# A change to a kernel

A Trainium2 kernel in raw Bass. Each change is traced through the code before it is run; then its result is given, and at the end why.

## The inputs

From the reference program:

~~~python
kernel_name = 'mk_conv_seq_d4_conv_nchw512_r2_d8dd5d'
~~~

The reference program's inputs, by name, type and shape:

~~~text
x: float32 [16, 256, 32, 32]
L0_conv_Wq: float32 [128, 256]
L0_conv_bq: float32 [128]
L0_conv_Wk: float32 [128, 256]
L0_conv_bk: float32 [128]
L0_conv_Wv: float32 [128, 256]
L0_conv_bv: float32 [128]
L0_conv_Wr: float32 [256, 128]
L0_conv_br: float32 [256]
L0_conv_gamma: float32 [256]
L0_conv_beta: float32 [256]
L0_conv_running_mean: float32 [256]
L0_conv_running_var: float32 [256]
L1_conv_gn_scale: float32 [256]
L1_conv_gn_bias: float32 [256]
L1_conv_w_qkv: float32 [768, 256]
L1_conv_b_qkv: float32 [768]
L1_conv_w_proj: float32 [256, 256]
L1_conv_b_proj: float32 [256]
L2_conv_norm1_w: float32 [256]
L2_conv_norm1_b: float32 [256]
L2_conv_kv_w: float32 [512, 256]
L2_conv_kv_b: float32 [512]
L2_conv_norm2_w: float32 [256]
L2_conv_norm2_b: float32 [256]
L2_conv_out_w: float32 [256, 256]
L2_conv_out_b: float32 [256]
L3_conv_bias: float32 [256]
L3_conv_up_filter: float32 [12]
L3_conv_down_filter: float32 [12]
~~~

## The kernel

This version passes the check below. Parts that the changes do not touch are left out, as marked.

~~~python
from contextlib import ExitStack
import concourse.bass as bass
from concourse import mybir
ALU = mybir.AluOpType
ACT = mybir.ActivationFunctionType
AX_X = mybir.AxisListType.X
F32 = mybir.dt.float32
F32R = mybir.dt.float32r
B, C, H, W = 16, 256, 32, 32
P = 128
CT = C // P
N = H * W
HALF = N // 2
NT = N // P
CR = C // 2
Q4 = 4
HEADS, DH = 8, 32
GROUPS4 = HEADS // Q4
UNITS = GROUPS4 * 2
STACK = 3 * DH
EPS = 1e-5
UPH = 2 * H
TAPS = 12
ROOT2 = float(2.0 ** 0.5)
SLOPE = 0.2
VEC = {}
for _name, _n in (("bq", 1), ("bk", 1), ("bv", 1), ("br", CT), ("gamma", CT), ("beta", CT), ("mean", CT), ("var", CT),
                  ("gn1_scale", CT), ("gn1_bias", CT), ("b_qk", 2 * GROUPS4), ("b_proj", CT),
                  ("gn2_scale", CT), ("gn2_bias", CT), ("gn3_scale", CT), ("gn3_bias", CT), ("b_out", CT), ("b_fir", CT)):
    VEC[_name] = (sum(n for _, n in VEC.values()), _n)
NVEC = sum(n for _, n in VEC.values())
LEAD = 2
STEPS = UNITS * NT
SIDE = {
    1: ["q1a"], 2: ["q1b"], 3: ["proj0a", "proj0b", "proj1a"], 5: ["stats2a", "proj1b", "stats2b", "k1a", "k1b"],
    6: ["norm2a", "v1a"], 7: ["norm2b", "v1b"], 8: ["kv0"], 9: ["kv1"], 10: ["copy_x"], 11: ["kv2"], 12: ["kv3"],
    13: ["turn1", "kv4", "kv5", "rmax0", "l0qa"], 14: ["kv6", "rows1"], 15: ["kv7", "qe0", "l0qb", "kmax0"],
    16: ["l0ka", "kmax1"], 17: ["rmax1", "l0kb", "kmaxT"], 18: ["kmaxS"], 19: ["flipq", "flipk", "l0va", "l0vb"],
    20: ["flipv"], 21: ["corr0", "qe1", "corr1", "ksub0", "soft0a", "soft0b", "ksub1", "kexp0", "soft1", "kexp1"],
    22: ["qn0", "ctx0a", "ctx0b"], 24: ["soft2a"], 25: ["soft2b", "av0"], 26: ["qn1"], 27: ["av1", "y0a", "y0b"],
    28: ["y0t", "ctx1a", "turn2"], 29: ["ctx1b", "wr0a"], 30: ["qT0a"], 31: ["qT0b", "wr0b"], 32: ["qT1a"],
    33: ["stats1a", "qT1b", "wr1a"], 34: ["wr1b", "o20a", "o20b", "stats1b"], 35: ["stats3a", "o21a"],
    36: ["rows2", "norm1a"], 37: ["norm1b", "o21b"], 38: ["stats3b", "q0a", "q0b"], 39: ["norm3a", "k0a"],
    40: ["norm3b", "k0b", "gelu", "v0a"], 41: ["v0b", "z0a"], 42: ["z0b"], 44: ["zt0", "turn3", "z1a", "z1b"],
    45: ["wu00"], 46: ["wu01"], 47: ["hu00", "rows3"], 48: ["leaky00", "hu01"], 49: ["hu02", "leaky01", "zt1"],
    50: ["hu03", "leaky02"], 51: ["leaky03", "hd00a", "hd00b"], 52: ["hd01a"], 53: ["hd01b"], 54: ["wd0a", "wd0b"],
    55: ["wu10"], 56: ["wu11"], 57: ["hu10"], 58: ["leaky10", "hu11"], 59: ["leaky11", "hd10a"], 60: ["hu12"],
    61: ["turn4", "hu13", "leaky12", "rows4"], 62: ["leaky13", "hd10b", "hd11a", "hd11b"], 63: ["wd1a", "wd1b"],
}
BANK = {
    "q0a": 7, "q0b": 6, "k0a": 6, "k0b": 7, "q1a": 6, "q1b": 7, "k1a": 6, "k1b": 7, "v0a": 6, "v0b": 7, "v1a": 7,
    "v1b": 6, "proj0a": 6, "o20a": 6, "wr0a": 6, "qT0a": 7, "z0a": 6, "proj0b": 7, "o20b": 7, "wr0b": 7, "qT0b": 6,
    "z0b": 7, "hd00a": 6, "hd00b": 7, "hd01a": 6, "hd01b": 7, "proj1a": 6, "o21a": 6, "wr1a": 6, "qT1a": 6, "z1a": 7,
    "proj1b": 7, "o21b": 6, "wr1b": 7, "qT1b": 7, "z1b": 6, "hd10a": 6, "hd10b": 6, "hd11a": 7, "hd11b": 6, "l0qa": 6,
    "l0qb": 7, "l0ka": 6, "l0kb": 7, "l0va": 6, "l0vb": 7, "corr0": 6, "av0": 7, "corr1": 7, "av1": 6, "kv0": 7,
    "kv1": 6, "kv2": 7, "kv3": 6, "kv4": 6, "kv5": 7, "kv6": 7, "kv7": 6, "kmaxT": 6, "kmaxS": 7, "norm1a": 7,
    "norm2a": 6, "norm3a": 7, "turn1": 7, "turn2": 6, "turn3": 6, "turn4": 6, "ctx0": 6, "ctx1": 7,
}
TAIL = (
# ... lines 60 to 67 left out
TAIL_BANK = {
# ... lines 69 to 74 left out
}
def bank_of(name, i):
    return TAIL_BANK[name] if i == B - 1 else BANK.get(name, 6)
OF_B = ("q1a", "q1b", "k1a", "k1b", "v1a", "v1b", "turn", "rows")
OF_J = ("l0", "flip", "corr", "soft", "av", "y0", "wr", "stats1", "norm1", "q0", "k0", "v0")
FIRST = [name for names in SIDE.values() for name in names if name.startswith(OF_J)]
def beside(n, i, j):
    for name in SIDE.get(n, ()):
        if name == "copy_x" or name.startswith(OF_B) or (i is not None and not name.startswith(OF_J)) \
                or (j is not None and name.startswith(OF_J)):
            yield name
START = 1
class Signal:
    def __init__(self, sem, per_image, size=1):
        self.sem, self.per_image, self.size = sem, per_image, size
    def __call__(self, image, k):
        image, away = image if isinstance(image, tuple) else (image, 0)
        return image * (self.per_image * self.size) + ((away * self.per_image + k) * self.size + START)
def number(image):
    return image[0] + image[1] if isinstance(image, tuple) else image
def chain_kernel(nc, x, weights, vectors, rows, filters, consts, recd, out):
    with ExitStack() as ctx:
        def sb(name, shape, dt=F32, over=None):
            return (over or ctx).enter_context(nc.sbuf_tensor(name, shape, dt))
        looped = []
        def signal(name, per_image, size=1):
            made = Signal(ctx.enter_context(nc.semaphore(name)), per_image, size)
            if per_image:
                looped.append(made)
            return made
        ps = ctx.enter_context(nc.psum_tensor("ps", [P, 8, HALF], F32))
        wq0 = sb("wq0", [P, CT, 3 * CR])
        wr0 = sb("wr0", [P, C])
        wqk1 = sb("wqk1", [P, CT, 4 * P])
        wv1 = sb("wv1", [P, CT, C])
        wp1 = sb("wp1", [P, CT, C])
        wkv2 = sb("wkv2", [P, CT, 2 * C])
        wo2 = sb("wo2", [P, CT, C])
        vec = sb("vec", [P, NVEC])
        rowc = sb("rowc", [P, 3 * C])
        ident = sb("ident", [P, P])
        avg8 = sb("avg8", [P, P])
        avg16 = sb("avg16", [P, P])
        up_m = sb("up_m", [P, P])
        dn_m = sb("dn_m", [P, UPH])
        inv0 = sb("inv0", [P, CT])
        add0 = sb("add0", [P, CT])
        minus_half = sb("minus_half", [P, CT])
        b_z = sb("b_z", [P, CT])
        xb = sb("xb", [P, CT, N])
        xa = sb("xa", [P, CT, N])
        st6 = sb("st6", [P, 3, CT, 2, 6])
        mv = sb("mv", [P, 3, CT, 2])
        sq = sb("sq", [P, 3, CT])
        gm = sb("gm", [P, 3, CT, 2])
        gsq = sb("gsq", [P, 3, CT])
        gve = sb("gve", [P, 3, CT])
        rstd = sb("rstd", [P, 3, CT])
        ga = sb("ga", [P, 3, CT])
        gma = sb("gma", [P, 3, CT])
        gb = sb("gb", [P, 3, CT])
        spare = sb("spare", [P, 1])
        xn1 = sb("xn1", [P, CT, N])
        ks = sb("ks", [P, HEADS, N], F32R)
        qs = sb("qs", [P, UNITS, Q4, HALF], F32R)
        vo = sb("vo", [P, NT, HEADS, DH])
        mxh = sb("mxh", [P, 4 * Q4, 2])
        sumh = sb("sumh", [P, 2, 4 * Q4, 2])
        apart = sb("apart", [P, 4 * Q4, 2])
        rsum = sb("rsum", [P, 4 * Q4])
        stat = sb("stat", [P, 2, 4 * Q4])
        srow = sb("srow", [8 * Q4, P])
        prob = sb("prob", [P, 2, Q4, HALF])
        recs = sb("recs", [P, HALF])
        att1 = sb("att1", [P, GROUPS4, N])
        with ExitStack() as own:
            hi1 = sb("hi1", [P, 2, N], F32R, over=own)
            lo1 = sb("lo1", [P, 2, N], F32R, over=own)
        qT0 = sb("qT0", [P, H, 32])
        kT0 = sb("kT0", [P, H, 32])
        vT0 = sb("vT0", [P, W, 32])
        mx0 = sb("mx0", [P, 32])
        sum0 = sb("sum0", [P, 32])
        sb("region_end", [P, 192 + 3 * C])
        cmx = sb("cmx", [P, C])
        ctx2 = sb("ctx2", [P, CT, C])
        slots0 = xn1
        e0, pT0 = (slots0[:, m, :].rearrange("p (c n) -> p c n", n=32) for m in range(2))
        y0 = e0
        yc0 = qT0
        xn2 = sb("xn2", [P, CT, N])
        o3 = xn2
        rmx = sb("rmx", [P, NT])
        qsum = sb("qsum", [P, NT])
        qrec = sb("qrec", [P, NT])
        cmc = sb("cmc", [P, CT])
        crec = sb("crec", [P, CT])
        u2 = sb("u2", [P, 2, 2, 2, HALF])
        k2 = sb("k2", [P, NT, C])
        qe = sb("qe", [P, NT, C])
        with ExitStack() as own:
            v2 = sb("v2", [P, NT, C + 1], over=own)
        t1 = sb("t1", [P, CT, N])
        sb("v2_end", [P, NT])
        qc = k2[:, :, :].rearrange("p t c -> p (t c)").rearrange("p (a n) -> p a n", a=CT)
        o2 = qe[:, :, :].rearrange("p t c -> p (t c)").rearrange("p (a n) -> p a n", a=CT)
        zs = qc
        d1 = qc
        u1 = o2
        def v(name, i=0):
            at = VEC[name][0]
            return vec[:, at + i:at + i + 1]
        def vv(name):
            at, n = VEC[name]
            return vec[:, at:at + n]
        def both(at):
            return ps[:, at:at + 2, :].rearrange("p a n -> p (a n)")
        def gn_ps(n, i):
            return ps[:, bank_of(f"norm{n + 1}a", i) if n else BANK["norm1a"], 0:2 * CT].rearrange("p (c s) -> p c s", s=2)
        early_in = signal("early_in", 0)
        started = signal("started", 0)
        consts_in = signal("consts_in", 0)
        prep_v = signal("prep_v", 0)
        prep_p = signal("prep_p", 0)
        x_in = signal("x_in", 2, 16)
        xa_in = signal("xa_in", 1, 16)
        l0_mm = signal("l0_mm", 6)
# ... lines 202 to 266 left out
        t1_ok = signal("t1_ok", CT)
# ... lines 268 to 277 left out
        early = [(wq0, weights["wq0"]), (vec, vectors), (ident, consts["ident"])]
        loads = [(wr0, weights["wr0"]), (avg8, consts["avg8"]), (wqk1, weights["wqk1"]), (rowc, rows),
                 (wv1, weights["wv1"]), (wp1, weights["wp1"]), (wkv2, weights["wkv2"]), (wo2, weights["wo2"]),
                 (avg16, consts["avg16"]), (up_m, filters["up_m"]), (dn_m, filters["dn_m"])]
        PREP_V = 5
        PREP_P = 5
        MAX_BANKS = (2, 3, 5)
        def periods(eng, first, period, last):
            first()
            period(0, None, 1)
            with eng.Fori(1, B - 1) as b:
                period((b, 0), (b, -1), (b, 1))
            period(B - 1, B - 2, None)
            last(B - 1)
        def copied(eng, n, *images):
            if n % 4 or not isinstance(images[0], tuple):
                return images
            register = eng.alloc_register(f"image_at_step{n}")
            eng.reg_mov(register, images[0][0])
            copy = eng.snap(register, min_val=1, max_val=B - 2)
            return [(copy, away) for _, away in images]
        def turn_at(n):
            return (n - 1) // NT + 1 if n % NT == NT - LEAD else None
        block = ctx.enter_context(nc.Block())
        @block.sync
        def _(sp):
            def load(j):
                for ct in range(CT):
                    sp.dma_start(xb[:, ct, :], x[number(j), ct * P:(ct + 1) * P, :]).then_inc(x_in.sem, 16)
            def copy_x(b, i, j):
                if i is not None:
                    sp.wait_ge(xn2_ok.sem, xn2_ok(i, 2))
                sp.dma_start(xa[:, :, :], xb[:, :, :]).then_inc(xa_in.sem, 16)
                if j is not None:
                    sp.wait_ge(xa_in.sem, xa_in(b, 1))
                    load(j)
            def stack(b, before, g, part):
# ... lines 315 to 318 left out
                for h in range(Q4):
                    for r, of in enumerate(((hi1, lo1, hi1), (hi1, hi1, lo1))[part]):
                        at = slice(DH * r, DH * r + DH)
                        src = of[DH * h:DH * h + DH, part, :]
                        if part:
                            sp.dma_start(ks[at, g * Q4 + h, :].bitcast(F32), src.bitcast(F32))\
                              .then_inc(stack_ok[g].sem, 16)
                        else:
                            sp.dma_start(qs[at, 2 * g:2 * g + 2, h, :].bitcast(F32),
                                         src.bitcast(F32).rearrange("p (a n) -> p a n", a=2))\
                              .then_inc(stack_ok[g].sem, 16)
            def rows_in(b, u):
                sp.wait_ge(row_ok.sem, row_ok(b, u + 1))
                sp.dma_start(qs[STACK:STACK + 1, u % UNITS, :, :].bitcast(F32), srow[0:4 * Q4, :])\
                    .then_inc(row_in.sem, 16)
            def reciprocals_out(b, t):
                sp.wait_ge(row_ok.sem, row_ok(b, t + 1))
                sp.wait_ge(recs_in.sem, recs_in(b, t - 1))
                sp.dma_start(recd.rearrange("h (t n) -> (h t) n", n=P), srow[4 * Q4:8 * Q4, :])\
                    .then_inc(recd_in.sem, 16)
            def reciprocals_in(b, t):
                sp.wait_ge(recd_in.sem, recd_in(b, t))
                sp.dma_start(recs[:, :], recd.unsqueeze(1).to_broadcast([Q4, DH, HALF])).then_inc(recs_in.sem, 16)
            def store(i, ct):
                sp.wait_ge(o3_ok.sem, o3_ok(i, ct + 1))
                sp.dma_start(out[number(i), ct * P:(ct + 1) * P, :], o3[:, ct, :]).then_inc(stored.sem, 16)
            def side(name, b, i, j):
                if name == "copy_x":
                    copy_x(b, i, j)
                elif name in ("q1b", "k1b"):
                    stack(b, i, 1, int(name == "k1b"))
                elif name in ("q0b", "k0b"):
                    stack(j, b, 0, int(name == "k0b"))
                elif name in ("wd0b", "wd1b"):
                    store(i, int(name[2]))
                elif name.startswith("turn"):
                    t = int(name[4])
                    reciprocals_out(b, t)
                    if t < UNITS or j is not None:
                        rows_in(b, t)
                elif name.startswith("rows"):
                    reciprocals_in(b, int(name[4]))
            def first():
                load(0)
                for dst, src in early:
                    sp.dma_start(dst[tuple(slice(None) for _ in dst.shape)], src).then_inc(early_in.sem, 16)
                for made in looped:
                    sp.sem_inc(made.sem, START)
                sp.sem_inc(started.sem, 1)
                for dst, src in loads:
                    sp.dma_start(dst[tuple(slice(None) for _ in dst.shape)], src).then_inc(consts_in.sem, 16)
                for name in FIRST:
                    if name != "k0b":
                        side(name, None, None, 0)
                rows_in(0, 0)
            def period(b, i, j):
                for n in range(STEPS):
                    b, i, j = copied(sp, n, b, i, j)
                    for name in [*beside(2 * n, i, j), *beside(2 * n + 1, i, j)]:
                        side(name, b, i, j)
            def last(i):
                for name in TAIL:
                    side(name, None, i, None)
# ... lines 382 to 396 left out
            def side(name, b, i, j):
                if name in ("norm1a", "norm2a", "norm3a"):
                    n = int(name[4]) - 1
                    pool.wait_ge(gn_v[n].sem, gn_v[n](j if n == 0 else i, 10 if n == 0 else 9))
                    pool.tensor_tensor(rstd[:, n, :], gve[:, n, :], minus_half[:, :], ALU.pow).then_inc(gn_p[n].sem, 1)
            def first():
                for name in FIRST:
                    side(name, None, None, 0)
            def period(b, i, j):
                for n in range(STEPS):
                    b, i, j = copied(pool, n, b, i, j)
                    for name in [*beside(2 * n, i, j), *beside(2 * n + 1, i, j)]:
                        side(name, b, i, j)
            def last(i):
                for name in TAIL:
                    side(name, None, i, None)
            periods(pool, first, period, last)
        @block.vector
        def _(dve):
            def prepare():
# ... lines 417 to 419 left out
                def prepared(ins):
                    nonlocal done
                    done += 1
                    ins.then_inc(prep_v.sem, 1)
                prepared(dve.tensor_scalar(up_m[:, :], up_m[:, :], 2.0, None, ALU.mult))
                prepared(dve.tensor_scalar(dn_m[:, :], dn_m[:, :], ROOT2 ** 0.5, None, ALU.mult))
                dve.tensor_tensor(b_z[:, :], vv("b_out"), vv("b_fir"), ALU.add)
                dve.tensor_scalar(wqk1[:, :, :], wqk1[:, :, :], float(DH) ** -0.25, None, ALU.mult)
# ... lines 428 to 438 left out
            def stepper(n, i, k):
                def step(ins):
                    nonlocal k
                    k += 1
                    ins.then_inc(gn_v[n].sem, 1)
                def last():
                    dve.wait_ge(gn_v[n].sem, gn_v[n](i, k))
                return step, last
            def stats(n, i, src, ct):
                step, last = stepper(n, i, ct)
                for half in range(2):
                    ins = dve.bn_stats(st6[:, n, ct, half, :], src[:, ct, half * HALF:(half + 1) * HALF])
                step(ins)
                if ct < CT - 1:
                    return
                last()
                dve.memset(spare[:, :], 0.0)
# ... lines 456 to 474 left out
            def factors(n, i, scale, bias):
# ... lines 476 to 485 left out
                last()
            def apply_norm(n, dst, src, ok):
                for ct in range(CT):
                    dve.tensor_scalar(dst[:, ct, :], src[:, ct, :], ga[:, n, ct:ct + 1], gb[:, n, ct:ct + 1],
                                      ALU.mult, ALU.add).then_inc(ok.sem, 1)
            def turn(j, m):
                dst, pattern = ((qT0, "p (h w) -> p h w"), (kT0, "p (h w) -> p h w"), (vT0, "p (h w) -> p w h"))[m]
                dve.wait_ge(l0_sb.sem, l0_sb(j, 2 * m + 2))
                dve.transpose(dst[:, :, :], slots0[:, m % 2, :].rearrange(pattern, h=H)).then_inc(tr0.sem, 1)
            def less_max(j, half, bank):
                at = slice(16 * half, 16 * half + 16)
                scores = ps[:, bank, :].rearrange("p (c j) -> p c j", j=32)
                dve.wait_ge(corr0.sem, corr0(j, half + 1))
# ... lines 499 to 503 left out
            def weights_turned0(j):
                dve.wait_ge(exp0.sem, exp0(j, 1))
                dve.transpose(pT0, e0).then_inc(pT0_ok.sem, 1)
            def weights_summed0(j):
                dve.tensor_reduce(sum0[:, :], e0, AX_X, ALU.add).then_inc(sum0_ok.sem, 1)
                dve.wait_ge(sum0_ok.sem, sum0_ok(j, 1))
                dve.reciprocal(sum0[:, :], sum0[:, :]).then_inc(sum0_ok.sem, 1)
            def result0(j, half, bank):
                at = slice(16 * half, 16 * half + 16)
                dve.wait_ge(sum0_ok.sem, sum0_ok(j, 2))
                dve.wait_ge(av0.sem, av0(j, half + 1))
                dve.tensor_tensor(y0[:, at, :], ps[:, bank, :].rearrange("p (c n) -> p c n", n=32),
                                  sum0[:, at].unsqueeze(2).to_broadcast([P, 16, 32]), ALU.mult).then_inc(y0_ok.sem, 1)
            def result_turned0(j):
                dve.wait_ge(y0_ok.sem, y0_ok(j, 2))
                dve.transpose(yc0[:, :, :].rearrange("p h w -> p w h"),
                              y0.rearrange("p c w -> p w c")).then_inc(yc0_ok.sem, 1)
            def residual0(j, ct, hf, bank):
                at = slice(hf * HALF, (hf + 1) * HALF)
                dve.wait_ge(wr_mm.sem, wr_mm(j, 2 * ct + hf + 1))
                dve.scalar_tensor_tensor(out=xb[:, ct, at], in0=ps[:, bank, :], scalar=inv0[:, ct:ct + 1],
                                         in1=xb[:, ct, at], op0=ALU.mult, op1=ALU.add).then_inc(res0.sem, 1)
            def low(b, g, part, hf, bank):
                k = 2 * g + part
                at = slice(hf * HALF, (hf + 1) * HALF)
                dve.wait_ge(hi1_ok.sem, hi1_ok(b, 2 * k + hf + 1))
                dve.scalar_tensor_tensor(out=lo1[:, part, at], in0=ps[:, bank, :], scalar=v("b_qk", k),
                                         in1=hi1[:, part, at].bitcast(F32), op0=ALU.add, op1=ALU.subtract)\
                    .then_inc(lo1_ok.sem, 1)
            def values_in(b, g, m, bank):
                dve.wait_ge(v1_mm.sem, v1_mm(b, 2 * g + m + 1))
                dve.tensor_tensor(vo[:, 4 * m:4 * m + 4, g * Q4:(g + 1) * Q4, 0:DH],
                                  ps[:, bank, :].rearrange("p (s h d) -> p s h d", s=4, d=DH),
                                  rowc[:, g * P:(g + 1) * P].rearrange("p (s h d) -> p s h d", s=1, d=DH)
                                  .to_broadcast([P, 4, Q4, DH]), ALU.add).then_inc(v1_ok.sem, 1)
            def max_steps(b, m, pair):
                k = 4 * (2 * (m % 2) + pair) + m % NT // 2
                for e in range(2):
                    at = Q4 * m + 2 * pair + e
                    dve.wait_ge(max_mm.sem, max_mm(b, at + 1))
                    dve.tensor_reduce(mxh[:, k, e:e + 1], ps[:, MAX_BANKS[at % 3], :], AX_X, ALU.max,
                                      negate=True).then_inc(max_ok.sem, 1)
            def maxima_joined(b, t):
                dve.wait_ge(max_ok.sem, max_ok(b, Q4 * NT * (t + 1)))
                dve.wait_ge(row_mm.sem, row_mm(b, t))
                dve.tensor_tensor(stat[:, 0, :].bitcast(F32R), mxh[:, :, 0], mxh[:, :, 1], ALU.min).then_inc(join_v.sem, 1)
                dve.wait_ge(join_v.sem, join_v(b, 2 * t + 1))
                dve.tensor_tensor(apart[:, :, :], stat[:, 0, :].unsqueeze(2).to_broadcast([P, 4 * Q4, 2]), mxh[:, :, :],
                                  ALU.subtract).then_inc(join_v.sem, 1)
                dve.wait_ge(join_v.sem, join_v(b, 2 * t + 2))
# ... lines 554 to 569 left out
            def normalise(b, u):
                g, th = u // 2, u % 2
                dve.wait_ge(av_mm.sem, av_mm(b, (u + 1) * NT))
                dve.wait_ge(recs_in.sem, recs_in(b, u + 1))
                dve.tensor_tensor(att1[:, g, th * HALF:(th + 1) * HALF], ps[:, 4, :], recs[:, :],
                                  ALU.mult).then_inc(att_ok.sem, 1)
            def residual1(i, ct, hf, bank):
                at = slice(hf * HALF, (hf + 1) * HALF)
                dve.wait_ge(proj_mm.sem, proj_mm(i, 2 * ct + hf + 1))
                dve.wait_ge(xa_in.sem, xa_in(i, 1))
                dve.scalar_tensor_tensor(out=xa[:, ct, at], in0=ps[:, bank, :], scalar=v("b_proj", ct),
                                         in1=xa[:, ct, at], op0=ALU.add, op1=ALU.add).then_inc(x2_ok.sem, 1)
            def kv_in(i, t):
                if t == 0:
                    dve.memset(v2[:, :, C:C + 1], 1.0).then_inc(ones2.sem, 1)
                bank = bank_of(f"kv{t}", i)
                dve.wait_ge(kv_mm.sem, kv_mm(i, t + 1))
                dve.tensor_tensor(k2[:, t, :], ps[:, bank, 0:C], rowc[:, C:2 * C], ALU.add).then_inc(kv_ok.sem, 1)
                dve.tensor_tensor(v2[:, t, 0:C], ps[:, bank, C:2 * C], rowc[:, 2 * C:3 * C], ALU.add).then_inc(kv_ok.sem, 1)
            def k_maxima(i, m):
                if m == 0:
                    dve.wait_ge(kv_ok.sem, kv_ok(i, 2 * NT))
                dve.tensor_reduce(cmx[:, m * P:(m + 1) * P], k2[:, :, m * P:(m + 1) * P].rearrange("p t d -> p d t"),
                                  AX_X, ALU.max).then_inc(cmx_ok.sem, 1)
            def q_maxima(i, m):
                dve.wait_ge(kv_ok.sem, kv_ok(i, NT * m + NT))
                at = slice(4 * m, 4 * m + 4)
                dve.tensor_reduce(rmx[:, at], k2[:, at, :], AX_X, ALU.max, negate=True).then_inc(rmx_ok.sem, 1)
            def k_maxima_joined(i):
                dve.wait_ge(cmt_mm.sem, cmt_mm(i, 1))
                dve.tensor_reduce(cmc[:, :], ps[:, bank_of("kmaxT", i), 0:C].rearrange("p (a n) -> p a n", a=CT), AX_X, ALU.max)\
                    .then_inc(cmc_ok.sem, 1)
            def spread_in(i):
                dve.wait_ge(cmb_mm.sem, cmb_mm(i, 1))
                dve.tensor_copy(cmx[:, :], ps[:, bank_of("kmaxS", i), 0:C]).then_inc(cmb_ok.sem, 1)
            def k_less_max(i, m):
                at = slice(4 * m, 4 * m + 4)
                dve.wait_ge(cmb_ok.sem, cmb_ok(i, 1))
                dve.wait_ge(qe_ok.sem, qe_ok(i, 4 * m + 4))
                dve.tensor_tensor(k2[:, at, :], k2[:, at, :], cmx[:, :].unsqueeze(1).to_broadcast([P, 4, C]),
                                  ALU.subtract).then_inc(ksub.sem, 1)
# ... lines 611 to 618 left out
            def context_in(i, ct):
                dve.wait_ge(ctx_mm.sem, ctx_mm(i, ct + 1))
                dve.reciprocal(crec[:, ct:ct + 1], ps[:, bank_of(f"ctx{ct}", i), C:C + 1]).then_inc(crec_ok.sem, 1)
                dve.wait_ge(crec_ok.sem, crec_ok(i, ct + 1))
                dve.tensor_scalar(ctx2[:, ct, :], ps[:, bank_of(f"ctx{ct}", i), 0:C], crec[:, ct:ct + 1], None,
                                  ALU.mult).then_inc(ctx_ok.sem, 1)
            def q_turned(i, m, hf, bank):
                dve.wait_ge(qt_mm.sem, qt_mm(i, 2 * m + hf + 1))
                dve.tensor_copy(qc[:, m, hf * HALF:(hf + 1) * HALF], ps[:, bank, :]).then_inc(qc_ok.sem, 1)
            def z_in(i, ct, hf):
                at = slice(hf * HALF, (hf + 1) * HALF)
                dve.wait_ge(z_mm.sem, z_mm(i, 2 * ct + hf + 1))
                dve.scalar_tensor_tensor(out=zs[:, ct, at], in0=ps[:, bank_of(f"z{ct}{'ab'[hf]}", i), :],
                                         scalar=b_z[:, ct:ct + 1], in1=xn2[:, ct, at],
                                         op0=ALU.add, op1=ALU.add).then_inc(zs_ok.sem, 1)
            def z_turned(i, ct):
                dve.wait_ge(zs_ok.sem, zs_ok(i, 2 * ct + 2))
                dve.transpose(t1[:, ct, :].rearrange("p (c h) -> p h c", h=H),
                              zs[:, ct, :].rearrange("p (h w) -> p h w", w=W)).then_inc(t1_ok.sem, 1)
            def wide_turned(i, ct, half):
                dve.wait_ge(wu_mm.sem, wu_mm(i, 2 * ct + half + 1))
                dve.transpose(u1[:, half, :].rearrange("p (c w) -> p c w", w=W),
                              both(bank_of(f"wu{ct}{half}", i)).rearrange("p (c h) -> p c h", h=H)).then_inc(u1_ok.sem, 1)
            def leaky(i, ct, q):
                dve.wait_ge(u2_in.sem, u2_in(i, 4 * ct + q + 1))
                tile = u2[:, q // 2, q % 2, :, :].rearrange("p a n -> p (a n)")
                dve.scalar_tensor_tensor(out=tile, in0=tile, scalar=SLOPE, in1=tile,
                                         op0=ALU.mult, op1=ALU.max).then_inc(u2_ok.sem, 1)
            def short_turned(i, ct, half, p):
                dve.wait_ge(hd_mm.sem, hd_mm(i, 4 * ct + 2 * half + p + 1))
                if ct == 0 and half == 0:
                    dve.wait_ge(t1_ok.sem, t1_ok(i, CT))
                dve.transpose(d1[:, p, :].rearrange("p (h c) -> p c h", h=H)[:, 16 * half:16 * half + 16, :],
                              ps[:, bank_of(f"hd{ct}{half}{'ab'[p]}", i), :].rearrange("p (c w) -> p c w", w=W))\
                    .then_inc(d1_ok.sem, 1)
            def result3(i, ct):
                dve.wait_ge(wd_mm.sem, wd_mm(i, ct + 1))
                dve.transpose(o3[:, ct, :].rearrange("p (h w) -> p h w", w=W),
                              both(bank_of(f"wd{ct}", i)).rearrange("p (h c) -> p h c", h=H)).then_inc(o3_ok.sem, 1)
            def side(name, b, i, j):
                digit = int(name[-1]) if name[-1].isdigit() else None
# ... lines 660 to 777 left out
            def last(i):
                normalise(i, UNITS - 1)
                for name in TAIL:
                    side(name, None, i, None)
            periods(dve, first, period, last)
        @block.scalar
        def _(act):
# ... lines 785 to 804 left out
            def halves(b, t):
                act.wait_ge(join_v.sem, join_v(b, 2 * t + 2))
                act.activation(apart[:, :, :], apart[:, :, :], ACT.Exp).then_inc(apart_ok.sem, 1)
# ... lines 808 to 815 left out
            def high(b, g, part, hf, bank):
                k = 2 * g + part
                act.wait_ge(qk1_mm.sem, qk1_mm(b, 2 * k + hf + 1))
                if g == 1 and hf == 0:
                    act.wait_ge(stack_ok[0].sem, stack_ok[0](b, 6 * Q4))
                act.activation(hi1[:, part, hf * HALF:(hf + 1) * HALF], ps[:, bank, :], ACT.Identity,
                               bias=v("b_qk", k)).then_inc(hi1_ok.sem, 1)
            def side(name, b, i, j):
                digit = int(name[-1]) if name[-1].isdigit() else None
                part = "ab".find(name[-1])
                if name.startswith("l0"):
                    qkv0(j, b, "qkv".index(name[2]), part, BANK[name])
                elif name == "soft1":
                    act.wait_ge(sub0.sem, sub0(j, 2))
                    act.activation(e0, e0, ACT.Exp).then_inc(exp0.sem, 1)
                elif name in ("q0a", "q0b", "k0a", "k0b"):
                    high(j, 0, int(name[0] == "k"), part, BANK[name])
                elif name in ("q1a", "q1b", "k1a", "k1b"):
                    high(b, 1, int(name[0] == "k"), part, BANK[name])
                elif name in ("qe0", "qe1"):
                    act.wait_ge(rmx_ok.sem, rmx_ok(i, digit + 1))
                    for t in range(4 * digit, 4 * digit + 4):
                        act.activation(qe[:, t, :], k2[:, t, :], ACT.Exp, bias=rmx[:, t:t + 1],
                                       accum_out=qsum[:, t:t + 1]).then_inc(qe_ok.sem, 1)
                elif name in ("kexp0", "kexp1"):
                    at = slice(4 * digit, 4 * digit + 4)
                    act.wait_ge(ksub.sem, ksub(i, digit + 1))
                    act.activation(k2[:, at, :], k2[:, at, :], ACT.Exp).then_inc(ke_ok.sem, 1)
                elif name in ("o20a", "o20b", "o21a", "o21b"):
                    ct = int(name[2])
                    act.wait_ge(o2_mm.sem, o2_mm(i, 2 * ct + part + 1))
                    act.activation(o2[:, ct, part * HALF:(part + 1) * HALF], ps[:, bank_of(name, i), :], ACT.Copy)                        .then_inc(o2_ok.sem, 1)
                elif name == "gelu":
                    act.wait_ge(gn_v[2].sem, gn_v[2](i, 12))
                    for ct in range(CT):
                        act.activation(o2[:, ct, :], o2[:, ct, :], ACT.Gelu, bias=gb[:, 2, ct:ct + 1],
                                       scale=ga[:, 2, ct:ct + 1]).then_inc(g2_ok.sem, 1)
                elif name.startswith("hu"):
                    ct, q = int(name[2]), digit
                    act.wait_ge(hu_mm.sem, hu_mm(i, 4 * ct + q + 1))
                    act.activation(u2[:, q // 2, q % 2, :, :].rearrange("p a n -> p (a n)"), both(bank_of(name, i)), ACT.Copy)                        .then_inc(u2_in.sem, 1)
            def stack_keys():
                act.wait_ge(lo1_ok.sem, lo1_ok(0, 4))
                act.wait_ge(hi1_ok.sem, hi1_ok(0, 4))
                for h in range(Q4):
                    for r, of in enumerate((hi1, hi1, lo1)):
                        act.dma_start(ks[DH * r:DH * r + DH, h, :].bitcast(F32),
                                      of[DH * h:DH * h + DH, 1, :].bitcast(F32)).then_inc(stack_ok[0].sem, 16)
# ... lines 864 to 890 left out
            def last(i):
                for name in TAIL:
                    side(name, None, i, None)
            periods(act, first, period, last)
        @block.tensor
        def _(pe):
            pe.wait_ge(started.sem, 1)
            pe.wait_ge(early_in.sem, 16 * len(early))
            def product(dst, pairs):
                for n, (lhsT, rhs) in enumerate(pairs):
                    ins = pe.matmul(dst, lhsT, rhs, start=(n == 0), stop=(n == len(pairs) - 1))
                return ins
            def half(hf, weights, src, bank):
                return product(ps[:, bank, :],
                               [(w, s[:, hf * HALF:(hf + 1) * HALF]) for w, s in zip(weights, src)])
            def channel_tiles(t):
                return [t[:, ct, :] for ct in range(CT)]
            def average(n, i, matrix):
                pe.wait_ge(gn_v[n].sem, gn_v[n](i, 6 if n == 0 else 5))
                pe.matmul(gn_ps(n, i), matrix[:, :], mv[:, n, :, :], start=True, stop=True).then_inc(gn_mm[n].sem, 1)
            def logits(b, n, pair, i):
                u, s = n // NT, n % NT
                for h in (2 * pair, 2 * pair + 1):
# ... lines 914 to 920 left out
                    pe.matmul(ps[:, k % 2, :], ks[0:STACK + 1, (u // 2) * Q4 + h, s * P:(s + 1) * P],
                              qs[0:STACK + 1, u, h, :], start=True, stop=True).then_inc(s_mm.sem, 1)
            def max_products(b, m, pair, i=None):
                u, s = m // NT, m % NT
# ... lines 925 to 927 left out
                for e in range(2):
# ... lines 929 to 933 left out
                    pe.matmul(ps[:, MAX_BANKS[k % 3], :], qs[0:STACK, u, head, (s // 2) * P:(s // 2 + 1) * P],
                              ks[0:STACK, (u // 2) * Q4 + head, e * HALF:(e + 1) * HALF],
                              start=True, stop=True).then_inc(max_mm.sem, 1)
            def turn(b, t, joined=True):
                if joined:
                    pe.wait_ge(join_v.sem, join_v(b, 2 * t + 1))
                pe.wait_ge(rec_ok.sem, rec_ok(b, 3 * t))
                pe.transpose(ps[0:8 * Q4, BANK[f"turn{t}"] if t else 6, 0:P],
                             stat[:, :, :].rearrange("p a k -> p (a k)"), ident[:, :]).then_inc(row_mm.sem, 1)
# ... lines 943 to 1414 left out
            def qkv0(j, m, hf, bank):
                if m == 0 and hf == 0:
                    pe.wait_ge(x_in.sem, x_in(j, 2))
                half(hf, [wq0[:, kt, m * CR:(m + 1) * CR] for kt in range(CT)], channel_tiles(xb), bank).then_inc(l0_mm.sem, 1)
            def one_column(bank):
                pe.matmul(ps[:, bank, 0:1], ident[:, :], ident[:, 0:1], start=True, stop=True)
            def scores0(j, hf, bank):
                if hf == 0:
                    pe.wait_ge(l0_sb.sem, l0_sb(j, 6))
                    pe.wait_ge(tr0.sem, tr0(j, 2))
                one_column(bank)
                for c in range(16 * hf, 16 * hf + 16):
                    for r in range(Q4):
                        at = slice(32 * r, 32 * r + 32)
                        ins = pe.matmul(ps[at, bank, 32 * (c % 16):32 * (c % 16) + 32],
                                        qT0[at, :, c], kT0[at, :, c], start=True, stop=True)
                ins.then_inc(corr0.sem, 1)
            def values0(j, hf, bank):
                if hf == 0:
                    pe.wait_ge(tr0.sem, tr0(j, 3))
                    pe.wait_ge(pT0_ok.sem, pT0_ok(j, 1))
                one_column(bank)
                for c in range(16 * hf, 16 * hf + 16):
                    for r in range(Q4):
                        at = slice(32 * r, 32 * r + 32)
                        ins = pe.matmul(ps[at, bank, 32 * (c % 16):32 * (c % 16) + 32],
                                        pT0[at, c, :], vT0[at, :, c], start=True, stop=True)
                ins.then_inc(av0.sem, 1)
            def wr(j, ct, hf, bank):
                if ct == 0 and hf == 0:
                    pe.wait_ge(yc0_ok.sem, yc0_ok(j, 1))
                half(hf, [wr0[:, ct * P:(ct + 1) * P]], [yc0[:, :, :].rearrange("p h w -> p (h w)")], bank).then_inc(wr_mm.sem, 1)
            def qk1(b, g, part, hf, bank):
                k = 2 * g + part
                if k == 0 and hf == 0:
                    pe.wait_ge(xn1_ok.sem, xn1_ok(b, 2))
                half(hf, [wqk1[:, kt, k * P:(k + 1) * P] for kt in range(CT)], channel_tiles(xn1), bank).then_inc(qk1_mm.sem, 1)
            def v1(b, g, m, bank):
                for t in range(4 * m, 4 * m + 4):
                    ins = product(ps[:, bank, (t % 4) * P:(t % 4 + 1) * P],
                                  [(xn1[:, kt, t * P:(t + 1) * P], wv1[:, kt, g * P:(g + 1) * P]) for kt in range(CT)])
                ins.then_inc(v1_mm.sem, 1)
            def proj(i, ct, hf, bank):
                if ct == 0 and hf == 0:
                    pe.wait_ge(att_ok.sem, att_ok(i, UNITS))
                half(hf, [wp1[:, kt, ct * P:(ct + 1) * P] for kt in range(CT)], channel_tiles(att1), bank).then_inc(proj_mm.sem, 1)
            def kv(i, t):
                if t == 0:
                    pe.wait_ge(xn2_ok.sem, xn2_ok(i, 2))
                product(ps[:, bank_of(f"kv{t}", i), :],
                        [(xn2[:, kt, t * P:(t + 1) * P], wkv2[:, kt, :]) for kt in range(CT)]).then_inc(kv_mm.sem, 1)
            def maxima_turned(i):
                pe.wait_ge(cmx_ok.sem, cmx_ok(i, CT))
                for ct in range(CT):
                    ins = pe.transpose(ps[:, bank_of("kmaxT", i), ct * P:(ct + 1) * P], cmx[:, ct * P:(ct + 1) * P], ident[:, :])
                ins.then_inc(cmt_mm.sem, 1)
            def maxima_spread(i):
                pe.wait_ge(cmc_ok.sem, cmc_ok(i, 1))
                for ct in range(CT):
                    ins = pe.matmul(ps[:, bank_of("kmaxS", i), ct * P:(ct + 1) * P], cmc[:, ct:ct + 1].to_broadcast([P, P]),
                                    ident[:, :], start=True, stop=True)
                ins.then_inc(cmb_mm.sem, 1)
            def context(i, ct, m):
                if ct == 0:
                    pe.wait_ge(ke_ok.sem, ke_ok(i, m + 1))
                for t in range(4 * m, 4 * m + 4):
                    ins = pe.matmul(ps[:, bank_of(f"ctx{ct}", i), 0:C + 1], k2[:, t, ct * P:(ct + 1) * P], v2[:, t, :],
                                    start=(t == 0), stop=(t == NT - 1))
                if m == 1:
                    ins.then_inc(ctx_mm.sem, 1)
            def q_turned(i, m, hf, bank):
                if m == 0:
                    pe.wait_ge(qn_ok.sem, qn_ok(i, 4 * hf + 4))
                for t in range(4):
                    ins = pe.transpose(ps[:, bank, t * P:(t + 1) * P], qe[:, 4 * hf + t, m * P:(m + 1) * P],
                                       ident[:, :])
                ins.then_inc(qt_mm.sem, 1)
            def o2_product(i, ct, hf, bank):
                if ct == 0:
                    pe.wait_ge(qc_ok.sem, qc_ok(i, 3 + hf))
                    pe.wait_ge(ctx_ok.sem, ctx_ok(i, CT))
                half(hf, [ctx2[:, kt, ct * P:(ct + 1) * P] for kt in range(CT)], channel_tiles(qc), bank).then_inc(o2_mm.sem, 1)
            def z_product(i, ct, hf):
                if ct == 0 and hf == 0:
                    pe.wait_ge(g2_ok.sem, g2_ok(i, 2))
                half(hf, [wo2[:, kt, ct * P:(ct + 1) * P] for kt in range(CT)], channel_tiles(o2),
                     bank_of(f"z{ct}{'ab'[hf]}", i)).then_inc(z_mm.sem, 1)
            def wide(i, ct, half):
                if half == 0:
                    pe.wait_ge(t1_ok.sem, t1_ok(i, ct + 1))
                for p in range(2):
                    rows = slice(64 * p, 64 * p + 64)
                    ins = pe.matmul(ps[:, bank_of(f"wu{ct}{half}", i) + p, :], up_m[rows, :], t1[rows, ct, half * HALF:(half + 1) * HALF],
                                    start=True, stop=True)
                ins.then_inc(wu_mm.sem, 1)
            def tall(i, ct, q):
                if q == 0:
                    pe.wait_ge(u1_ok.sem, u1_ok(i, 2 * ct + 2))
                for g in range(2):
                    rows = slice(64 * g, 64 * g + 64)
                    ins = pe.matmul(ps[:, bank_of(f"hu{ct}{q}", i) + g, :], up_m[rows, :], u1[rows, q // 2, (q % 2) * HALF:(q % 2 + 1) * HALF],
                                    start=True, stop=True)
                ins.then_inc(hu_mm.sem, 1)
            def short(i, ct, half, p):
                pe.wait_ge(u2_ok.sem, u2_ok(i, 4 * ct + 2 * half + p + 1))
                for g in range(2):
                    ins = pe.matmul(ps[64 * g:64 * g + 64, bank_of(f"hd{ct}{half}{'ab'[p]}", i), :], dn_m[:, :],
                                    u2[:, half, p, g, :], start=True, stop=True)
                ins.then_inc(hd_mm.sem, 1)
            def narrow(i, ct, hh):
                if hh == 0:
                    pe.wait_ge(d1_ok.sem, d1_ok(i, 4 * ct + 4))
                for p in range(2):
                    ins = pe.matmul(ps[64 * p:64 * p + 64, bank_of(f"wd{ct}", i) + hh, :], dn_m[:, :],
                                    d1[:, p, hh * HALF:(hh + 1) * HALF], start=True, stop=True)
                if hh == 1:
                    ins.then_inc(wd_mm.sem, 1)
            def side(name, b, i, j):
                digit = int(name[-1]) if name[-1].isdigit() else None
                part = "ab".find(name[-1])
                bank_free(name, b, i, j)
                if name.startswith("turn"):
                    turn(b, digit, digit < UNITS or j is not None)
                elif name.startswith("l0"):
                    qkv0(j, "qkv".index(name[2]), part, BANK[name])
                elif name.startswith("corr"):
                    scores0(j, digit, BANK[name])
                elif name.startswith("av"):
                    values0(j, digit, BANK[name])
                elif name in ("wr0a", "wr0b", "wr1a", "wr1b"):
                    wr(j, int(name[2]), part, BANK[name])
                elif name == "norm1a":
                    average(0, j, avg8)
                elif name in ("q0a", "q0b", "k0a", "k0b"):
                    qk1(j, 0, int(name[0] == "k"), part, BANK[name])
                elif name in ("q1a", "q1b", "k1a", "k1b"):
                    qk1(b, 1, int(name[0] == "k"), part, BANK[name])
                elif name in ("v0a", "v0b"):
                    v1(j, 0, part, BANK[name])
                elif name in ("v1a", "v1b"):
                    v1(b, 1, part, BANK[name])
                elif name.startswith("proj"):
                    proj(i, int(name[4]), part, bank_of(name, i))
                elif name == "norm2a":
                    average(1, i, avg16)
                elif name == "norm3a":
                    average(2, i, avg16)
                elif name.startswith("kv"):
                    kv(i, digit)
                elif name == "kmaxT":
                    maxima_turned(i)
                elif name == "kmaxS":
                    maxima_spread(i)
                elif name.startswith("ctx"):
                    context(i, int(name[3]), part)
                elif name in ("qT0a", "qT0b", "qT1a", "qT1b"):
                    q_turned(i, int(name[2]), part, bank_of(name, i))
                elif name in ("o20a", "o20b", "o21a", "o21b"):
                    o2_product(i, int(name[2]), part, bank_of(name, i))
                elif name in ("z0a", "z0b", "z1a", "z1b"):
                    z_product(i, int(name[1]), part)
                elif name.startswith("wu"):
                    wide(i, int(name[2]), digit)
                elif name.startswith("hu"):
                    tall(i, int(name[2]), digit)
                elif name.startswith("hd"):
                    short(i, int(name[2]), int(name[3]), part)
                elif name.startswith("wd"):
                    narrow(i, int(name[2]), part)
            def first():
                for name in FIRST:
# ... lines 1586 to 1611 left out
                            values(of, before, i)
                        for name in beside(2 * n + pair, i, j):
                            side(name, b, i, j)
            def last(i):
                values(i, STEPS - 1)
                for name in TAIL:
                    side(name, None, i, None)
            periods(pe, first, period, last)
def kernel(x, **w):
    import numpy as np
    import concourse.bacc as bacc
    from concourse.bass_utils import run_bass_kernel_spmd
    def tiles(a):
        a = np.asarray(a)
        return np.ascontiguousarray(a.reshape(-1, P, a.shape[-1]).transpose(1, 0, 2))
    def toeplitz(taps, index):
        padded = np.concatenate([np.asarray(taps)[::-1], np.zeros(1, np.float32)])
        return padded[np.where((index >= 0) & (index < TAPS), index, TAPS)]
    a = {k: np.asarray(v) for k, v in w.items()}
    x = np.asarray(x)
    L0, L1, L2, L3 = "L0_conv_", "L1_conv_", "L2_conv_", "L3_conv_"
    arrays = {"x": np.ascontiguousarray(x.reshape(B, C, N))}
    arrays["wq0"] = tiles(np.concatenate([a[L0 + "Wq"], a[L0 + "Wk"], a[L0 + "Wv"]]).T)
    arrays["wr0"] = np.ascontiguousarray(a[L0 + "Wr"].T)
    qkv = a[L1 + "w_qkv"].reshape(GROUPS4, Q4, 3, DH, C)
    arrays["wqk1"] = tiles(qkv[:, :, 0:2].transpose(0, 2, 1, 3, 4).reshape(4 * P, C).T)
    arrays["wv1"] = tiles(qkv[:, :, 2].reshape(C, C).T)
    arrays["wp1"] = tiles(a[L1 + "w_proj"].T)
    arrays["wkv2"] = tiles(a[L2 + "kv_w"].T)
    arrays["wo2"] = tiles(a[L2 + "out_w"].T)
    b_qkv = a[L1 + "b_qkv"].reshape(GROUPS4, Q4, 3, DH)
    vectors = {"bq": a[L0 + "bq"], "bk": a[L0 + "bk"], "bv": a[L0 + "bv"], "br": a[L0 + "br"],
               "gamma": a[L0 + "gamma"], "beta": a[L0 + "beta"], "mean": a[L0 + "running_mean"],
               "var": a[L0 + "running_var"], "gn1_scale": a[L1 + "gn_scale"], "gn1_bias": a[L1 + "gn_bias"],
               "b_qk": b_qkv[:, :, 0:2].transpose(0, 2, 1, 3).reshape(-1), "b_proj": a[L1 + "b_proj"],
               "gn2_scale": a[L2 + "norm1_w"], "gn2_bias": a[L2 + "norm1_b"],
               "gn3_scale": a[L2 + "norm2_w"], "gn3_bias": a[L2 + "norm2_b"],
               "b_out": a[L2 + "out_b"], "b_fir": a[L3 + "bias"]}
    arrays["vectors"] = np.ascontiguousarray(np.concatenate([vectors[k].reshape(-1, P) for k in VEC]).T)
    row = np.concatenate([b_qkv[:, :, 2].reshape(-1), a[L2 + "kv_b"]])
    arrays["rows"] = np.ascontiguousarray(np.broadcast_to(row, (P, row.size)))
    wide = toeplitz(a[L3 + "up_filter"], 2 * np.arange(W)[:, None] - np.arange(UPH)[None] + 6)
    arrays["up_m"] = np.zeros((2, 2, W, 2, UPH), np.float32)
    arrays["up_m"][:, 0, :, 0] = arrays["up_m"][:, 1, :, 1] = wide
    arrays["up_m"] = arrays["up_m"].reshape(P, P)
    arrays["dn_m"] = np.zeros((2, UPH, 2, W), np.float32)
    narrow = toeplitz(a[L3 + "down_filter"], np.arange(UPH)[:, None] - 2 * np.arange(W)[None] + 5)
    arrays["dn_m"][0, :, 0] = arrays["dn_m"][1, :, 1] = narrow
    arrays["dn_m"] = arrays["dn_m"].reshape(P, UPH)
    arrays["ident"] = np.eye(P, dtype=np.float32)
    for name, size in (("avg8", 8), ("avg16", 16)):
        arrays[name] = np.kron(np.eye(P // size), np.full((size, size), 1.0 / size)).astype(np.float32)
    nc = bacc.Bacc("TRN2", target_bir_lowering=False, num_devices=1, dynamic_dma_scratch_size=1024)
    ap = {k: nc.dram_tensor("in_" + k, t.shape, mybir.dt.from_np(t.dtype), kind="ExternalInput").ap()
          for k, t in arrays.items()}
    out = nc.dram_tensor("out", (B, C, N), F32, kind="ExternalOutput").ap()
    recd = nc.dram_tensor("recd", (Q4, HALF), F32, kind="Internal").ap()
    chain_kernel(nc, ap["x"], ap, ap["vectors"], ap["rows"], ap, ap, recd, out)
    got = run_bass_kernel_spmd(nc, [{"in_" + k: t for k, t in arrays.items()}], core_ids=[0])
    return got.results[0]["out"].reshape(B, C, H, W)
~~~

## The check

Each version is built for the chip and then run in the instruction-level simulator with its race detector on. The run must end, and the outputs must be finite and agree with the reference within bounds. A version can fail by a data race, a semaphore race, a deadlock, NaN or inf, wrong values, a read of memory that it has not written, or a refusal by the build. The simulator fills memory that was never written with NaN and refuses most reads of bytes that still belong to an earlier tile.

## Change 1, to the kernel above

~~~diff
--- before.py
+++ after.py
@@ -11,6 +11,7 @@
 CT = C // P
 N = H * W
 HALF = N // 2
+QUART = N // 4
 NT = N // P
 CR = C // 2
 Q4 = 4
@@ -115,8 +116,8 @@
         ident = sb("ident", [P, P])
         avg8 = sb("avg8", [P, P])
         avg16 = sb("avg16", [P, P])
-        up_m = sb("up_m", [P, P])
-        dn_m = sb("dn_m", [P, UPH])
+        up_m = sb("up_m", [P, UPH])
+        dn_m = sb("dn_m", [P, W])
         inv0 = sb("inv0", [P, CT])
         add0 = sb("add0", [P, CT])
         minus_half = sb("minus_half", [P, CT])
@@ -1499,34 +1500,48 @@
                     pe.wait_ge(g2_ok.sem, g2_ok(i, 2))
                 half(hf, [wo2[:, kt, ct * P:(ct + 1) * P] for kt in range(CT)], channel_tiles(o2),
                      bank_of(f"z{ct}{'ab'[hf]}", i)).then_inc(z_mm.sem, 1)
+            def up_tile(r, k, bank, src):
+                rows, cols = slice(32 * r, 32 * r + 32), slice(64 * k, 64 * k + 64)
+                return pe.matmul(ps[cols, bank + r // 2, (r % 2) * QUART:(r % 2 + 1) * QUART], up_m[rows, :], src[rows],
+                                 start=True, stop=True)
             def wide(i, ct, half):
                 if half == 0:
                     pe.wait_ge(t1_ok.sem, t1_ok(i, ct + 1))
-                for p in range(2):
-                    rows = slice(64 * p, 64 * p + 64)
-                    ins = pe.matmul(ps[:, bank_of(f"wu{ct}{half}", i) + p, :], up_m[rows, :], t1[rows, ct, half * HALF:(half + 1) * HALF],
-                                    start=True, stop=True)
+                for k in range(2):
+                    at = k * HALF + half * QUART
+                    for r in range(4):
+                        ins = up_tile(r, k, bank_of(f"wu{ct}{half}", i), t1[:, ct, at:at + QUART])
                 ins.then_inc(wu_mm.sem, 1)
             def tall(i, ct, q):
                 if q == 0:
                     pe.wait_ge(u1_ok.sem, u1_ok(i, 2 * ct + 2))
                 for g in range(2):
-                    rows = slice(64 * g, 64 * g + 64)
-                    ins = pe.matmul(ps[:, bank_of(f"hu{ct}{q}", i) + g, :], up_m[rows, :], u1[rows, q // 2, (q % 2) * HALF:(q % 2 + 1) * HALF],
-                                    start=True, stop=True)
+                    at = (q % 2) * HALF + g * QUART
+                    for r in range(4):
+                        ins = up_tile(r, g, bank_of(f"hu{ct}{q}", i), u1[:, q // 2, at:at + QUART])
                 ins.then_inc(hu_mm.sem, 1)
+            def down_tile(k, j, dst, src):
+                rows = slice(64 * k, 64 * k + 64)
+                return pe.matmul(dst[32 * j:32 * j + 32], dn_m[rows, :], src[rows], start=True, stop=True)
             def short(i, ct, half, p):
+                bank = bank_of(f"hd{ct}{half}{'ab'[p]}", i)
                 pe.wait_ge(u2_ok.sem, u2_ok(i, 4 * ct + 2 * half + p + 1))
-                for g in range(2):
-                    ins = pe.matmul(ps[64 * g:64 * g + 64, bank_of(f"hd{ct}{half}{'ab'[p]}", i), :], dn_m[:, :],
-                                    u2[:, half, p, g, :], start=True, stop=True)
+                one_column(bank)
+                for j in range(4):
+                    for g in range(2):
+                        ins = down_tile(g, j, ps[:, bank, g * QUART:(g + 1) * QUART],
+                                        u2[:, half, p, j // 2, (j % 2) * QUART:(j % 2 + 1) * QUART])
                 ins.then_inc(hd_mm.sem, 1)
             def narrow(i, ct, hh):
                 if hh == 0:
                     pe.wait_ge(d1_ok.sem, d1_ok(i, 4 * ct + 4))
-                for p in range(2):
-                    ins = pe.matmul(ps[64 * p:64 * p + 64, bank_of(f"wd{ct}", i) + hh, :], dn_m[:, :],
-                                    d1[:, p, hh * HALF:(hh + 1) * HALF], start=True, stop=True)
+                bank = bank_of(f"wd{ct}", i) + hh
+                one_column(bank)
+                for cb in range(4):
+                    for k in range(2):
+                        src = d1[:, cb // 2, hh * HALF:(hh + 1) * HALF].rearrange("p (h x g c) -> p h x g c", x=2, g=2, c=8)
+                        dst = ps[:, bank, :].rearrange("p (h k x c) -> p h k x c", k=2, x=2, c=8)
+                        ins = down_tile(k, cb, dst[:, :, k, :, :], src[:, :, :, cb % 2, :])
                 if hh == 1:
                     ins.then_inc(wd_mm.sem, 1)
             def side(name, b, i, j):
@@ -1651,13 +1666,9 @@
     row = np.concatenate([b_qkv[:, :, 2].reshape(-1), a[L2 + "kv_b"]])
     arrays["rows"] = np.ascontiguousarray(np.broadcast_to(row, (P, row.size)))
     wide = toeplitz(a[L3 + "up_filter"], 2 * np.arange(W)[:, None] - np.arange(UPH)[None] + 6)
-    arrays["up_m"] = np.zeros((2, 2, W, 2, UPH), np.float32)
-    arrays["up_m"][:, 0, :, 0] = arrays["up_m"][:, 1, :, 1] = wide
-    arrays["up_m"] = arrays["up_m"].reshape(P, P)
-    arrays["dn_m"] = np.zeros((2, UPH, 2, W), np.float32)
+    arrays["up_m"] = np.ascontiguousarray(np.tile(wide, (Q4, 1)))
     narrow = toeplitz(a[L3 + "down_filter"], np.arange(UPH)[:, None] - 2 * np.arange(W)[None] + 5)
-    arrays["dn_m"][0, :, 0] = arrays["dn_m"][1, :, 1] = narrow
-    arrays["dn_m"] = arrays["dn_m"].reshape(P, UPH)
+    arrays["dn_m"] = np.ascontiguousarray(np.tile(narrow, (2, 1)))
     arrays["ident"] = np.eye(P, dtype=np.float32)
     for name, size in (("avg8", 8), ("avg16", 16)):
         arrays[name] = np.kron(np.eye(P // size), np.full((size, size), 1.0 / size)).astype(np.float32)
~~~

### Trace

1. The diff, hunk by hunk.
- `QUART = N // 4` is 256.
- `up_m` shrinks from [128,128] to [128,64], and `dn_m` from [128,64] to [128,32].
- `up_tile` is new: K=32 rows at 32r, M=64 output partitions at 64k, bank + r//2, columns (r%2)*256.
- `wide` and `tall` now issue eight `up_tile` calls each. `wu_mm` and `hu_mm` still rise once.
- `down_tile` is new: K=64 rows at 64k, M=32 output partitions at 32j.
- `short` and `narrow` issue `one_column(bank)` and then eight `down_tile` calls. `hd_mm` and `wd_mm` keep their counts.
- The host arrays become `np.tile(wide, (Q4, 1))` and `np.tile(narrow, (2, 1))`.

2. Host shapes. `wide` is 32x64, and four copies give 128x64, which matches `sb("up_m", [P, UPH])`. `narrow` is 64x32, and two copies give 128x32, which matches `[P, W]`. The two printed scalings in `prepare` take `[:, :]`, so they cover the new tiles. SBUF use falls. These hunks close.

3. Does `wide` read the right channels? `z_turned` leaves t1 at partition 32r+w, free c*32+h, for channel 32r+c. With k=0, half=0 the range starts at 0. With k=1, half=1 it starts at 768, which is c=24..31. So c = 16k+8half+c8. The output lands at partition 64k+uw, flat column r*256+c8*32+h across `both(...)`. For r=3 that is bank+1, columns 256..511. The two banks are filled on all 128 partitions.

4. `wide_turned` takes c' = 8r+c8 and turns uw against h. u1 then holds partition 32(2k+uw//32)+h, free c'*32+(uw%32). `tall` at q=0, g=0 reads 0..255, which is r=0. At q=3, g=1 it reads half 1, 768..1023, which is r=3. The output for row group 2k+uwhi goes to partition 64g+uh, bank+k, column uwhi*256. The `hu` activation copies this into u2[64g+uh, half, q%2, k, uwhi*256+c8*32+uw], for channel 32(2(q%2)+g)+16k+8half+c8.

5. `short` with j=2k+uwhi reads `u2[:, half, p, j // 2, (j % 2) * QUART:...]` on rows 64g. It writes partitions 32j, columns g*256. First call: j=0, g=0, rows 0..63, columns 0..255. Last call: j=3, g=1, rows 64..127, columns 256..511. `short_turned` leaves d1 at partition 32j+uw, free h*32+16half+8g+c8.

6. `narrow` views 512 columns as h=16, x=2, g=2, c=8. It selects g=cb%2 in tile cb//2 and contracts the 64 uw values on rows 64k. The destination is partition 32cb+w, column h*32+16k+8x+c. The channel is 32cb+16k+8x+c, exactly what `result3` turns out. Both operands have free shape 16x2x8. Both k values fill the bank, so the value suspicion closes.

7. Are the waits still enough for the moved reads? `wide` now reads both 512-column parts of t1 at half 0. `t1_ok(i, ct + 1)` covers the whole ct, since `z_turned` is one instruction per ct. `tall` at q=0 waits `u1_ok(i, 2 * ct + 2)`, which is both halves. `short` waits for u2 tile 4ct+2half+p+1, the only one read. `narrow` waits for all four d1 writes. u1, u2 and d1 are still read by the same step for the same half or tile as before, so later overwrites keep their guards.

8. Does a semaphore fire too early? The increment sits on the last matmul of each group. The Trainium skill (TensorE: Matmul & The Clock Gate) states that matmuls start and finish in program order, also with packing. One increment on the last tile is therefore sound, and `wu_mm` still gives one per call.

9. Written bits. Every new matmul has `start=True` and `stop=True`, and none accumulates. A later start in the same bank and quadrant clears bits, not data. `one_column` writes column 0 on 128 partitions, and the tile products overwrite it. Its bank is the one the old code wrote at that point, after the same `bank_free`, whose body is left out. No value is lost here.

10. Can two row tiles meet in one bank? In `up_tile` for k=0, bank 6: r=0 reads rows 0..31 and writes partitions 0..63, bank 6, columns 0..255. The next instruction, r=1, reads rows 32..63 and writes partitions 0..63, bank 6, columns 256..511. The two are different row tiles, in the same bank and the same quadrants 0 and 1. r=2 and r=3 repeat this in bank 7, and no instruction stands between them.

11. Step 8 gives completion order, but does that exclude overlap? Packed row tiles start a few ns apart, while 256 columns stream for over 100 ns, so the writes overlap. The Trainium skill (PSUM — Partial Sum Buffer) warns that TensorE writes from different row tiles of one tiling mode into one bank x quadrant raise the collision error at four or more fp32 columns, disjoint columns included among the same-bank hazards. Here there are 256 columns. Queue order does not close it.

12. How did the earlier code stand? Old `wide` and `tall` used rows 64p with `bank + p`, one bank per row tile. `scores0` and `values0` pair row group r with output quadrant r, so row tiles in one bank never share a quadrant. Old `short` and `narrow` used all 128 rows. The new calls are the first to break this separation.

13. The down side. `short` with j=0: g=0 reads rows 0..63 and writes partitions 0..31, columns 0..255. g=1 reads rows 64..127 and writes the same partitions and bank, columns 256..511. `narrow` does the same with k=0 and k=1, interleaved in 16-column runs. `one_column` precedes the group but does not separate its members, so this is the same collision.

14. Operand legality. K=32 at 0/32/64/96 and M=32 at the same starts occur in `scores0`, and M=64 at 0/64 occurred in old `short`. The 32x64 and 64x32 tile shapes are new pairings. The Trainium skill does not say they are refused.

15. Weighing. The layout algebra, waits and counts hold. The remaining fault is the pair of adjacent matmuls from different row tiles in one bank and quadrant, first met in `wide` at r=0 and r=1. Whether the simulator flags two writes of one engine is not settled by the printed lines, so a pass stays quite possible. The forecast is a PSUM bank conflict.

Verdict before the run: it fails with a data race (chance of passing: 45 in 100).

### Result

The version failed with a data race.

~~~text
PsumBankConflict: PSUM bank conflict (core 0): PE WRITE(ps) and the earlier PE WRITE(ps) both use PSUM bank 6, partitions 0-31, and nothing orders them: the earlier instruction is PE instruction #1734 and engine PE is only synchronized with PE instructions through #1729. PSUM collision: two Tensor Engine matmuls from different row tiles (stationary operands at SBUF partitions 0 and 32, tiling mode 32x64) write the same PSUM bank quadrant (partitions 0-63 and 0-63) without ordering. The PE array runs different row tiles of one tiling mode concurrently; on trn2 this is NRT error 1004 (PSUM_COLLISION) at 4 or more fp32 columns per matmul and silently wrong sums at 1-2 columns.
Prior Instruction I-8952 :  PE Matmult wait:S[t1_ok]>=R[PE_tmp_8836] out=[dt.float32@ps_set+3072:[[4096, 64], [1, 256]]] in=[dt.float32@t1_set:[[2048, 32], [1, 256]], dt.float32@up_m_set:[[64, 32], [1, 64]]] start_tensor_calc=True stop_tensor_calc=True tile_size=(32, 64) tile_position=(0, 0) 
Current Instruction I-8953 :  PE Matmult out=[dt.float32@ps_set+3328:[[4096, 64], [1, 256]]] in=[dt.float32@t1_set+65536:[[2048, 32], [1, 256]], dt.float32@up_m_set+2048:[[64, 32], [1, 64]]] start_tensor_calc=True stop_tensor_calc=True tile_size=(32, 64) tile_position=(32, 0) 
~~~

## Trying a fix

Steps 10 and 11 found this fault: the message's row tiles at SBUF partitions 0 and 32, mode 32x64, bank 6, partitions 0-63, are `up_tile` with r=0 and r=1. Step 13 names the same slip in `short` and `narrow`. Each bank quadrant needs just one row tile.

~~~diff
--- before.py
+++ after.py
@@ -12,5 +12,4 @@
 N = H * W
 HALF = N // 2
-QUART = N // 4
 NT = N // P
 CR = C // 2
@@ -1501,23 +1500,18 @@
                 half(hf, [wo2[:, kt, ct * P:(ct + 1) * P] for kt in range(CT)], channel_tiles(o2),
                      bank_of(f"z{ct}{'ab'[hf]}", i)).then_inc(z_mm.sem, 1)
-            def up_tile(r, k, bank, src):
-                rows, cols = slice(32 * r, 32 * r + 32), slice(64 * k, 64 * k + 64)
-                return pe.matmul(ps[cols, bank + r // 2, (r % 2) * QUART:(r % 2 + 1) * QUART], up_m[rows, :], src[rows],
-                                 start=True, stop=True)
+            def up_tile(r, bank, src):
+                rows, cols = slice(32 * r, 32 * r + 32), slice(64 * (r % 2), 64 * (r % 2) + 64)
+                return pe.matmul(ps[cols, bank + r // 2, :], up_m[rows, :], src[rows], start=True, stop=True)
             def wide(i, ct, half):
                 if half == 0:
                     pe.wait_ge(t1_ok.sem, t1_ok(i, ct + 1))
-                for k in range(2):
-                    at = k * HALF + half * QUART
-                    for r in range(4):
-                        ins = up_tile(r, k, bank_of(f"wu{ct}{half}", i), t1[:, ct, at:at + QUART])
+                for r in range(4):
+                    ins = up_tile(r, bank_of(f"wu{ct}{half}", i), t1[:, ct, half * HALF:(half + 1) * HALF])
                 ins.then_inc(wu_mm.sem, 1)
             def tall(i, ct, q):
                 if q == 0:
                     pe.wait_ge(u1_ok.sem, u1_ok(i, 2 * ct + 2))
-                for g in range(2):
-                    at = (q % 2) * HALF + g * QUART
-                    for r in range(4):
-                        ins = up_tile(r, g, bank_of(f"hu{ct}{q}", i), u1[:, q // 2, at:at + QUART])
+                for r in range(4):
+                    ins = up_tile(r, bank_of(f"hu{ct}{q}", i), u1[:, q // 2, (q % 2) * HALF:(q % 2 + 1) * HALF])
                 ins.then_inc(hu_mm.sem, 1)
             def down_tile(k, j, dst, src):
@@ -1529,7 +1523,5 @@
                 one_column(bank)
                 for j in range(4):
-                    for g in range(2):
-                        ins = down_tile(g, j, ps[:, bank, g * QUART:(g + 1) * QUART],
-                                        u2[:, half, p, j // 2, (j % 2) * QUART:(j % 2 + 1) * QUART])
+                    ins = down_tile(j % 2, j, ps[:, bank, :], u2[:, half, p, j // 2, :])
                 ins.then_inc(hd_mm.sem, 1)
             def narrow(i, ct, hh):
@@ -1538,9 +1530,6 @@
                 bank = bank_of(f"wd{ct}", i) + hh
                 one_column(bank)
-                for cb in range(4):
-                    for k in range(2):
-                        src = d1[:, cb // 2, hh * HALF:(hh + 1) * HALF].rearrange("p (h x g c) -> p h x g c", x=2, g=2, c=8)
-                        dst = ps[:, bank, :].rearrange("p (h k x c) -> p h k x c", k=2, x=2, c=8)
-                        ins = down_tile(k, cb, dst[:, :, k, :, :], src[:, :, :, cb % 2, :])
+                for j in range(4):
+                    ins = down_tile(j % 2, j, ps[:, bank, :], d1[:, j // 2, hh * HALF:(hh + 1) * HALF])
                 if hh == 1:
                     ins.then_inc(wd_mm.sem, 1)
~~~

Up tiles give row tile r its own pair of quadrants in bank + r//2. Down tiles give quadrant j only row tile j%2. Channels land where the block-diagonal matrices put them, so the unchanged turns still fit, and all counts stay. The tile shapes and positions already built. The risk is a hazard between successive groups, whose `bank_free` waits are left out, or around `one_column`; reused banks are likely ordered by their readers. Chance of passing: 88 in 100.

The patched version passed the check.

The run confirms that no bank conflict is left and that the outputs agree; the patched version was not run on a chip. The patch cures the fault and keeps the small matrices and tiles, but gives up the 256-column pieces and their channel order. "Each bank quadrant needs just one row tile" is too strong: an ordering wait would also do. The hunks for `short` and `narrow` were not tested alone. The forecast guessed at `bank_free`.

## Why change 1 failed

The PSUM page of the Trainium skill gives the rule: TensorE writes from different row tiles of one tiling mode into one bank x quadrant must be kept apart, and queue order on PE is not enough. Before the change, `wide` and `tall` gave each 64-row tile its own bank, and `short` and `narrow` had no second row tile.

A chip would be harmed: the page measured error 1004 at four or more fp32 columns, and each product here has 256.

The trace in hindsight. Step 10 decided it, naming the exact pair. Step 11 supplied the rule and step 12 the contrast with the old code. Step 11's words "disjoint columns included" stretch the skill page, which says that of pairs of different engines; the message confirms it here for two TensorE writes, in two separate halves of one bank. The doubt in step 15, whether the simulator flags two writes of one engine, is settled: it does. The second site, in step 13 (`short` and `narrow`), was never flagged by itself: the first run stopped in the up tiles, and the patched version no longer has those pairs. The channel order of steps 3 to 6 was not run to the outputs either, since the patched version returns to the order of the kernel before the change. Step 9 leaned on the left-out `bank_free`.

To carry over. When a matmul is split into row tiles, list for each pair of matmuls that no wait orders, neighbours or not, the stationary start partition, PSUM bank and output quadrants. Two different row tiles of one tiling mode must not write the same bank and quadrant unordered, even at disjoint columns.
